# A change to a kernel

A Trainium2 kernel in raw Bass. Each change is traced through the code before it is run; then its result is given, and at the end why.

## The inputs

From the reference program:

~~~python
kernel_name = 'mk_gnn_resnorm_d2_gnn_r32_2d070c'
~~~

The reference program's inputs, by name, type and shape:

~~~text
x: float32 [3125, 64]
src: int32 [53125]
dst: int32 [53125]
edge_attr_3: float32 [53125, 3]
edge_attr_64: float32 [53125, 64]
L0_gnn_W: float32 [8, 64, 64]
L0_gnn_root: float32 [64, 64]
L0_gnn_gamma: float32 [64]
L0_gnn_beta: float32 [64]
L1_gnn_W1: float32 [64, 128]
L1_gnn_b1: float32 [128]
L1_gnn_W2: float32 [128, 64]
L1_gnn_b2: float32 [64]
L1_gnn_bn_gamma: float32 [64]
L1_gnn_bn_beta: float32 [64]
~~~

## The kernel

This version passes the check below. Parts that the changes do not touch are left out, as marked.

~~~python
from contextlib import ExitStack
import concourse.bass as bass
from concourse import mybir
F32 = mybir.dt.float32
I32 = mybir.dt.int32
U8 = mybir.dt.uint8
F8 = mybir.dt.float8e4
BF16 = mybir.dt.bfloat16
ALU = mybir.AluOpType
ACT = mybir.ActivationFunctionType
AX = mybir.AxisListType
def gnn_two_layers(nc, x, src, dst, ea3, ea64, wk_d, root_d, gamma0, beta0,
                   w1_d, b1_d, w2_d, b2_d, gamma1, beta1, out):
    P = 128
    N, C = x.shape
    E = src.shape[0]
    NK = wk_d.shape[0]
    HID = w1_d.shape[1]
    D = ea3.shape[1]
    SLOTS = 4
    CH = 8
# ... lines 22 to 27 stand in the diff
    ZW = KIN * WIN
    RW = CH * WIN
    NR = -(-(N + WIN) // RW)
    NPAD = NR * RW
    PN = 125
    NT = N // PN
    TPB = 7
    NB = -(-NT // TPB)
    FULL = E // P
    REST = E - FULL * P
    BLK = -(-T // P)
    LASTROWS = FULL - (BLK - 1) * P
# ... lines 40 to 46 stand in the diff
    HIGH_BITS = -0x0F0F0F10
    COUNT_SCALE = 512.0
    NOWHERE = -8192.0
    MAGIC = 12582912.0
    EPS = 1e-5
    assert N == PN * NT and NB <= 4 and BLK == 4 and D == 3 and NK == 8 and NAB == 7
    assert 0 <= LASTROWS < TB and P == 2 * C and HID == P and FULL == T - 1
    ctx = ExitStack()
    with ctx:
        def sb(name, shape, dt=F32):
            return ctx.enter_context(nc.sbuf_tensor(name, shape, dt))
        def sem(name):
# ... lines 59 to 74 stand in the diff
        ends = [sum(sizes[:n + 1]) for n in range(len(sizes))]
        lead = NT * NA // 4 - ends[-1]
        (ea3_rows, src_rows_f, dst_rows_f, w_lohi, w_pair, real, missed, missed2, srcf, srcj, steps_bad,
         src_rows, dst_rows, xt) = (
# ... lines 79 to 82 left out
        src_rows = src_rows.bitcast(I32).rearrange("p (b e) -> p b e", b=BLK)
        dst_rows = dst_rows.bitcast(I32).rearrange("p (b e) -> p b e", b=BLK)
        w_lohi = w_lohi.rearrange("p (d t s) -> p d t s", d=D, s=2)
        w_pair = w_pair.rearrange("p (t s) -> p t s", s=4)
        whot = sb("whot", [P, 2, CH, ZW])
# ... lines 88 to 94 stand in the diff
        xt = xt[0:C, :]
        hid = rows[:, :, :, :].rearrange("p s t c -> p (s t c)")[:, 0:N]
        xroot = u[0:PN, 0:NT * C].rearrange("p (t c) -> p t c", c=C)
        ident = sb("ident", [P, P])
        ones = sb("ones", [P, P])
        iota_i = sb("iota_i", [P, PAIRS], I32)
        iota_f = sb("iota_f", [P, RW])
        wk = sb("wk", [C, NK, C])
# ... lines 103 to 106 left out
        vecs = sb("vecs", [PN, 5, C])
        h = pair[0:PN, :, :, :].rearrange("p s t w -> p (s t w)").bitcast(F32)[:, 0:NT * C].rearrange(
            "p (t c) -> p t c", c=C)
# ... lines 110 to 116 stand in the diff
        std = sb("std", [PN, C])
        scale = sb("scale", [PN, C])
        ln_sum = sb("ln_sum", [PN, NT])
        ln_mean = sb("ln_mean", [PN, NT])
# ... lines 121 to 128 stand in the diff
        fb_idx = sb("fb_idx", [P, 1], I32)
        fb_rel = sb("fb_rel", [P, 2])
        fb_hot = sb("fb_hot", [P, RW])
        fb_whot = rows[:, 1, :, :].rearrange("p t c -> p (t c)")[:, 0:CH * ZW].rearrange(
            "p (t k w) -> p t k w", k=KIN, w=WIN)
        table = basis[0:PN, :, :].rearrange("p t k -> p (t k)").bitcast(BF16)[:, 0:NT * SPLIT * C].rearrange(
            "p (t c) -> p t c", c=SPLIT * C)
        x1_dram = nc.dram_tensor("x1_scratch", (N, C), F32).ap()
        ps = ctx.enter_context(nc.psum_tensor("ps", [P, 8, 512], F32))
        z_ps, t_ps, m_ps = ps[:, 0:2, :], ps[:, 2:4, :], ps[:, 4:4 + MB, :]
        iota_ps = ps[:, 7, 0:PAIRS]
        hot_ps = ps[:, 7, 304:304 + RW]
        pads_set = sem("pads_set")
# ... lines 142 to 148 stand in the diff
        src_col_ready, dst_col_ready, basis_in = sem("src_col_ready"), sem("dst_col_ready"), sem("basis_in")
        base_ready = sem("base_ready")
        base_spread, missed_ready, missed_summed, flag_ready = (
            sem("base_spread"), sem("missed_ready"), sem("missed_summed"), sem("flag_ready"))
        over_ready, over_summed, over_flag_ready = sem("over_ready"), sem("over_summed"), sem("over_flag_ready")
        xt_turned, xt_ready, xroot_done, xroot_ready = (
            sem("xt_turned"), sem("xt_ready"), sem("xroot_done"), sem("xroot_ready"))
        idx_ready = sem("idx_ready")
        begun = sem("begun")
        gathered = [sem(f"gathered{s}") for s in range(SLOTS)]
# ... lines 159 to 167 stand in the diff
        fb_idx_ready = [sem("fb0_idx_ready"), sem("fb1_idx_ready")]
        fb_w, fb_t = [sem("fb0_w"), sem("fb1_w")], [sem("fb0_t"), sem("fb1_t")]
        fb_step, fb_added = [sem("fb0_step"), sem("fb1_step")], [sem("fb0_added"), sem("fb1_added")]
# ... lines 171 to 199 left out
        def _(sp):
            sp.wait_ge(pads_set, 3)
            def load_rows(tile, d, loaded, per):
                lead = (BLK - 1) * P * P
                view = d if per == 1 else d.rearrange("e d -> (e d)")
# ... lines 205 to 208 left out
                sp.dma_start(tile[LASTROWS:LASTROWS + 1, BLK - 1, 0:REST * per],
                             view[FULL * P * per:E * per].rearrange("(r k) -> r k", r=1)).then_inc(loaded, 16)
# ... lines 211 to 215 left out
            sp.dma_start(wk[:, :, :], wk_d.rearrange("k i o -> i k o")).then_inc(weights_loaded, 16)
# ... lines 217 to 223 left out
            def load_ea(c, s):
                sp.wait_ge(z_done, c * 2 + 2)
                sp.dma_start(rows[:, s, :, C:P], ea64_full[:, bass.ds(c * CH, CH), :]).then_inc(ea_loaded[s], 16)
            with sp.Fori(0, NCH // SLOTS - 1) as i:
                for s in range(SLOTS):
                    load_ea(i * SLOTS + s, s)
            for s in range(SLOTS - 1):
                load_ea(NCH - SLOTS + s, s)
            sp.wait_ge(z_done, NCH * 2)
            sp.dma_start(rows[0:REST, SLOTS - 1, CH - 1, C:P], ea64[FULL * P:E, :]).then_inc(ea_rest_loaded, 16)
            sp.wait_ge(ea_rest_loaded, 16)
            sp.dma_start(rows[:, SLOTS - 1, 0:CH - 1, C:P], ea64_full[:, FULL - CH + 1:FULL, :]).then_inc(
                ea_loaded[SLOTS - 1], 16)
            sp.wait_ge(flag_ready, 1)
            flag = sp.value_load(missed_any[0:1, 0:1], min_val=0, max_val=1 << 30)
            with sp.If(flag > 0):
                sp.wait_ge(agg_done, 1)
                with sp.Fori(0, FULL) as t:
                    sp.wait_ge(fb_added[0], t * NR + 1)
                    sp.dma_start(rows[:, 0, 0, C:P], ea64[bass.ds(t * P, P), :]).then_inc(fb_ea, 16)
                sp.wait_ge(fb_added[0], FULL * NR + 1)
                sp.dma_start(rows[0:REST, 0, 0, C:P], ea64[FULL * P:E, :]).then_inc(fb_ea, 16)
            for b in range(NB):
                ts = bank_tiles(b)
                sp.wait_ge(out_ready, b + 1)
                sp.dma_start(node_major(out)[:, ts[0]:ts[-1] + 1, :],
                             res[:, ts[0]:ts[-1] + 1, :]).then_inc(out_stored, 16)
            sp.wait_ge(out_stored, 16 * NB)
        @block.gpsimd
        def _(pool):
            nc.gpsimd.memset(ident[:, :], 0.0).then_inc(pool_step, 1)
            nc.gpsimd.iota(iota_i[:, :], pattern=[[1, PAIRS]], base=0, channel_multiplier=0).then_inc(iota_ready, 1)
# ... lines 256 to 273 stand in the diff
                    pool.wait_ge(fb_added[layer], t * NR + 1)
                    pool.sem_inc(begun, 1)
                    pool.indirect_dma_start(
                        rows[:, 0, 0, 0:C], None, of,
                        bass.IndirectOffsetOnAxis(ap=fb_idx[:, 0:1], axis=0)).then_inc(fb_fetched[layer], 16)
            pool.wait_ge(flag_ready, 1)
            flag = pool.value_load(missed_any[0:1, 0:1], min_val=0, max_val=1 << 30)
# ... lines 281 to 284 left out
            flag1 = pool.value_load(missed_any[0:1, 1:2], min_val=0, max_val=1 << 30)
# ... lines 286 to 289 left out
        def _(pe):
            pe.wait_ge(ident_ready, 1)
            def turn_rows(dstp, rows_of, turned):
                for b in range(BLK):
                    n = P if b < BLK - 1 else TB
                    last = nc.tensor.transpose(dstp[:, b * P:b * P + n], rows_of(b)[0:n, :], ident[0:n, 0:n])
# ... lines 296 to 303 left out
            nc.tensor.matmul(ps[:, 6, 0:T], ones[0:1, :], base_f[0:1, 0:T], start=True, stop=True)
            nc.tensor.matmul(ps[:, 4, 0:T], ones[0:1, :], base_f[0:1, 1:T + 1],
# ... lines 306 to 310 left out
            nc.tensor.matmul(ps[0:1, 5, 0:1], missed_row[:, 0:1], ones[:, 0:1],
                             start=True, stop=True).then_inc(missed_summed, 1)
            pe.wait_ge(x_loaded, 16)
            for g in range(-(-NT // 4)):
                if g >= 2:
                    pe.wait_ge(xt_ready, g - 1)
                for j in range(4 * g, min(4 * g + 4, NT)):
                    last = nc.tensor.transpose(t_ps[0:C, g % 2, (j % 4) * PN:(j % 4 + 1) * PN],
                                               x_nm[:, j, :], ident[0:PN, 0:PN])
                last.then_inc(xt_turned, 1)
            pe.wait_ge(xt_ready, -(-NT // 4))
            pe.wait_ge(basis_in, 1)
            pe.wait_ge(weights_loaded, 96)
            for b in range(NB):
                for j in bank_tiles(b):
                    last = nc.tensor.matmul(ps[0:PN, b, (j % TPB) * C:(j % TPB + 1) * C],
                                            xt[:, j * PN:(j + 1) * PN], root[:, :], start=True, stop=True)
# ... lines 328 to 386 stand in the diff
                with pe.Fori(0, T) as t:
                    with pe.Fori(0, NR) as r:
                        n = t * NR + r
# ... lines 390 to 392 left out
                        for half in range(2):
                            last = nc.tensor.matmul(
                                z_ps[:, half, 0:CH // 2 * ZW], rows[:, 0, 0, :],
                                fb_whot[:, half * (CH // 2):(half + 1) * (CH // 2), :, :].rearrange(
                                    "p w k n -> p (w k n)"), start=True, stop=True)
# ... lines 398 to 404 stand in the diff
                    at = (j % TPB) * (C + 1)
                    last = nc.tensor.transpose(ps[0:PN, b, at:at + C + 1],
                                               agg[0:C + 1, 0, j * PN:(j + 1) * PN], ident[0:C + 1, 0:C + 1])
                last.then_inc(turned0, 1)
            def batch_sums(layer):
                for n, (wait, ready) in enumerate(((h_summed, sums_ready), (sq_summed, vars_ready))):
                    for b in range(NB):
                        pe.wait_ge(wait[layer], b + 1)
                        last = nc.tensor.matmul(ps[0:PN, 6 + n, 0:C], ones[0:PN, 0:PN], bank_sums[:, n, b, :],
                                                start=(b == 0), stop=(b == NB - 1))
                    last.then_inc(ready[layer], 1)
            batch_sums(0)
            def adj_part(b, j):
                return adj8[0:PN, j, b * AB:min((b + 1) * AB, N)]
            def sum_part(b, low):
                return ps[low:low + C, b, 0:min(AB, N - b * AB)]
            for tb in range(NB):
                pe.wait_ge(table_ready, tb + 1)
                for j in bank_tiles(tb):
                    for b in range(NAB):
                        nc.tensor.matmul(ps[:, b, 0:min(AB, N - b * AB)], table[:, j, 0:P], adj_part(b, j),
                                         start=(j == 0), stop=False, skip_group_check=True)
            pe.wait_ge(over_ready, 1)
            nc.tensor.matmul(ps[0:1, 7, 0:1], missed_row[:, 0:1], ones[:, 0:1], start=True, stop=False)
            nc.tensor.matmul(ps[0:1, 7, 0:1], over_row[:, 0:1], ones[0:PN, 0:1],
# ... lines 430 to 436 left out
            flag1 = pe.value_load(missed_any[0:1, 1:2], min_val=0, max_val=1 << 30)
            with pe.If(flag1 > 0):
                with pe.Fori(0, T) as t:
                    with pe.Fori(0, NR) as r:
# ... lines 441 to 443 left out
                        nc.tensor.matmul(ps[0:C, 7, 0:RW], rows[:, 0, 0, 0:C], fb_hot[:, :],
                                         start=True, stop=True).then_inc(fb_t[1], 1)
            def hid_bank(b):
                return (7, 0)[b % 2]
            for b in range(NAB):
                n = min(AB, N - b * AB)
# ... lines 450 to 455 left out
            for b in range(NB):
                for j in bank_tiles(b):
                    pe.wait_ge(hid_ready, j // 4 + 1)
                    last = nc.tensor.matmul(ps[0:PN, 1 + b, (j % TPB) * C:(j % TPB + 1) * C],
                                            hid[:, j * PN:(j + 1) * PN], w2[:, :], start=True, stop=True)
                last.then_inc(h1_ps_ready, 1)
# ... lines 462 to 472 stand in the diff
                nc.scalar.copy(xt[:, 4 * g * PN:4 * g * PN + n], t_ps[0:C, g % 2, 0:n]).then_inc(xt_ready, 1)
            act.wait_ge(xroot_done, 1)
            for b in range(NB):
                ts = bank_tiles(b)
                last = nc.scalar.copy(xroot[:, ts[0]:ts[-1] + 1, :],
# ... lines 478 to 513 stand in the diff
                    nc.scalar.copy(fb_idx[:, 0:1], src_col[:, bass.ds(t, 1)]).then_inc(fb_idx_ready[layer], 1)
                    if layer == 0:
                        with act.Fori(0, NR) as r:
                            n = t * NR + r
                            act.wait_ge(fb_z, n + 1)
# ... lines 519 to 525 stand in the diff
            with act.If(flag > 0):
                act.wait_ge(agg_done, 1)
                copy_fb_idx(0)
            def batch_and_layer_norm(layer):
                for b in range(NB):
                    ts = bank_tiles(b)
                    act.wait_ge(centred[layer], b + 1)
                    nc.scalar.activation(sq[:, ts[0]:ts[-1] + 1, :], h[:, ts[0]:ts[-1] + 1, :],
# ... lines 534 to 536 left out
                if layer == 0:
                    for b in range(NB):
                        ts = bank_tiles(b)
                        act.wait_ge(y_ready, b + 1)
                        nc.scalar.activation(sq[:, ts[0]:ts[-1] + 1, :], h[:, ts[0]:ts[-1] + 1, :],
                                             ACT.Exp).then_inc(exp_ready, 1)
                for b in range(NB):
                    ts = bank_tiles(b)
                    act.wait_ge(ln_centred[layer], b + 1)
                    nc.scalar.activation(sq[:, ts[0]:ts[-1] + 1, :], h[:, ts[0]:ts[-1] + 1, :],
# ... lines 547 to 551 left out
            flag1 = act.value_load(missed_any[0:1, 1:2], min_val=0, max_val=1 << 30)
            with act.If(flag1 > 0):
                act.wait_ge(x1_ready, NB)
# ... lines 555 to 569 left out
        def _(dve):
            steps = [0]
            def then_wait(instruction):
                steps[0] += 1
                instruction.then_inc(dve_step, 1)
                dve.wait_ge(dve_step, steps[0])
# ... lines 576 to 578 left out
            nc.vector.memset(ones[:, :], 1.0).then_inc(ones_ready, 1)
            nc.vector.memset(base_f[0:1, T:T + 1], float(N))
            nc.vector.memset(fb_rel[:, :], 0.0).then_inc(z_done, 2 * SLOTS)
            nc.vector.memset(agg[:, :, :], 0.0)
# ... lines 583 to 589 left out
            nc.vector.tensor_copy(src_col[:, T:T + AHEAD * CH], ps[:, 4, 0:AHEAD * CH])
            nc.vector.tensor_copy(srcf[:, :], ps[:, 4, 0:T])
            nc.vector.tensor_copy(src_col[:, 0:T], ps[:, 4, 0:T]).then_inc(src_col_ready, 1)
            dve.wait_ge(dst_turned, 1)
            nc.vector.tensor_copy(base_f[0:1, 0:T], ps[0:1, 5, 0:T]).then_inc(base_ready, 1)
# ... lines 595 to 604 stand in the diff
            nc.vector.scalar_tensor_tensor(out=srcp[:, 0:T], in0=srcj[:, :], scalar=-float(PN), in1=srcf[:, :],
                                           op0=ALU.mult, op1=ALU.add)
# ... lines 607 to 609 left out
            then_wait(nc.vector.tensor_tensor(rel[:, 0:T], dst_col[:, :], ps[:, 6, 0:T], ALU.subtract))
            then_wait(nc.vector.scalar_tensor_tensor(out=comb[:, 0:T], in0=srcj[:, :], scalar=float(WIN),
                                                     in1=rel[:, 0:T], op0=ALU.mult, op1=ALU.add))
            then_wait(nc.vector.tensor_scalar(real[:, :], dst_col[:, :], 0.0, None, ALU.is_ge))
            nc.vector.scalar_tensor_tensor(out=missed[:, :], in0=rel[:, 0:T], scalar=0.0, in1=real[:, :],
# ... lines 615 to 620 stand in the diff
            then_wait(nc.vector.tensor_tensor(missed[0:1, :], missed[0:1, :], steps_bad[0:1, :], ALU.add))
            then_wait(nc.vector.tensor_tensor(missed[0:1, :], missed[0:1, :], srcf[0:1, :], ALU.add))
            then_wait(nc.vector.tensor_tensor(missed[0:1, 0:1], missed[0:1, 0:1], base_f[0:1, 0:1], ALU.add))
            nc.vector.reduce_sum(missed_row[:, :], missed[:, :], axis=AX.X).then_inc(missed_ready, 1)
# ... lines 625 to 632 left out
            then_wait(nc.vector.tensor_scalar(w_lohi[:, :, :, 0], w_lohi[:, :, :, 1], -1.0, 1.0, ALU.mult, ALU.add))
            for hi in range(2):
                last = nc.vector.tensor_tensor(w_pair[:, :, 2 * hi:2 * hi + 2], w_lohi[:, 0, :, :],
                                               w_lohi[:, 1, :, hi:hi + 1].to_broadcast([P, T, 2]), ALU.mult)
            then_wait(last)
            for hi in range(2):
                last = nc.vector.tensor_tensor(basis[:, 0:T, 4 * hi:4 * hi + 4], w_pair[:, :, :],
                                               w_lohi[:, 2, :, hi:hi + 1].to_broadcast([P, T, 4]), ALU.mult)
            then_wait(last)
            dve.wait_ge(iota_ready, 1)
            nc.vector.tensor_copy(iota_f[:, :], iota_i[:, 0:RW])
            then_wait(nc.vector.tensor_copy(iota_ps, iota_i[:, :]))
            def each(v, n):
# ... lines 646 to 714 stand in the diff
                with dve.Fori(0, NR) as r:
                    n = t * NR + r
                    dve.wait_ge(fb_step[layer], n + t + 1)
                    one_hot = nc.vector.tensor_scalar(fb_hot[:, :], iota_f[:, :], fb_rel[:, 0:1], None, ALU.is_equal)
                    one_hot.then_inc(fb_step[layer], 1)
                    dve.wait_ge(fb_step[layer], n + t + 2)
                    if layer == 0:
                        for w in range(CH):
                            last = nc.vector.tensor_tensor(
                                fb_whot[:, w, :, :],
                                fb_hot[:, w * WIN:(w + 1) * WIN].rearrange("p (a n) -> p a n", a=1
                                                                           ).to_broadcast([P, KIN, WIN]),
                                basis[:, bass.ds(t, 1), :].rearrange("p a k -> p k a").to_broadcast([P, KIN, WIN]),
# ... lines 728 to 731 left out
                    nc.vector.tensor_scalar(fb_rel[:, 0:1], fb_rel[:, 0:1], float(-RW), None, ALU.add)
                    dve.wait_ge(fb_t[layer], n + 1)
                    view = into(r)
                    nc.vector.tensor_tensor(view, view, of, ALU.add).then_inc(fb_added[layer], 1)
                    dve.wait_ge(fb_added[layer], n + 2)
            flag = dve.value_load(missed_any[0:1, 0:1], min_val=0, max_val=1 << 30)
            with dve.If(flag > 0):
                dve.wait_ge(agg_done, 1)
                nc.vector.memset(agg[:, :, :], 0.0).then_inc(fb_added[0], 1)
# ... lines 741 to 745 left out
            def tiles_of(a, b):
                ts = bank_tiles(b)
# ... lines 748 to 750 left out
            def per_node(v, b):
                ts = bank_tiles(b)
                return v[:, ts[0]:ts[-1] + 1].rearrange("p (t a) -> p t a", a=1).to_broadcast([PN, len(ts), C])
            def sum_tiles(of, n, b, done):
                nc.vector.tensor_reduce(bank_sums[:, n, b, :], tiles_of(of, b).rearrange("p t c -> p c t"),
                                        AX.X, ALU.add).then_inc(done, 1)
            def batch_norm(layer, gamma, beta):
                dve.wait_ge(sums_ready[layer], 1)
                then_wait(nc.vector.tensor_scalar(mean[:, :], ps[0:PN, 6, 0:C], 1.0 / N, None, ALU.mult))
# ... lines 760 to 769 left out
                then_wait(nc.vector.reciprocal(std[:, :], std[:, :]))
                then_wait(nc.vector.tensor_tensor(scale[:, :], std[:, :], gamma, ALU.mult))
                for b in range(NB):
                    last = nc.vector.tensor_tensor(tiles_of(h, b), tiles_of(h, b), spread(scale[:, :], b), ALU.mult)
                then_wait(last)
# ... lines 775 to 778 left out
                if layer == 0:
                    dve.wait_ge(y_ready, NB)
                else:
                    then_wait(last)
            def layer_norm(layer, to, ready):
                for b in range(NB):
                    ts = bank_tiles(b)
                    last = nc.vector.tensor_reduce(ln_sum[:, ts[0]:ts[-1] + 1], tiles_of(h, b), AX.X, ALU.add)
                then_wait(last)
                then_wait(nc.vector.tensor_scalar(ln_mean[:, :], ln_sum[:, :], 1.0 / C, None, ALU.mult))
# ... lines 789 to 791 left out
                for b in range(NB):
                    ts = bank_tiles(b)
                    dve.wait_ge(ln_squared[layer], b + 1)
                    last = nc.vector.tensor_reduce(ln_sum[:, ts[0]:ts[-1] + 1], tiles_of(sq, b), AX.X, ALU.add)
                then_wait(last)
# ... lines 797 to 799 left out
                then_wait(nc.vector.reciprocal(ln_rstd[:, :], ln_std[:, :]))
                dve.wait_ge(ln_centred[layer], NB)
                for b in range(NB):
                    nc.vector.tensor_tensor(tiles_of(to, b), tiles_of(h, b), per_node(ln_rstd, b),
                                            ALU.mult).then_inc(ready, 1)
            for b in range(NB):
                ts = bank_tiles(b)
# ... lines 807 to 810 left out
                then_wait(nc.vector.tensor_scalar(inv, turned[:, :, C], 1.0, None, ALU.max))
                then_wait(nc.vector.reciprocal(inv, inv))
                then_wait(nc.vector.tensor_tensor(tiles_of(h, b), turned[:, :, 0:C], per_node(inv_cnt, b), ALU.mult))
# ... lines 814 to 822 left out
            then_wait(last)
# ... lines 824 to 827 left out
            then_wait(last)
            layer_norm(0, x1, x1_ready)
            dve.wait_ge(x1_ready, NB)
            for b in range(NB):
                for part in range(SPLIT):
                    left = x1 if part == 0 else sq
                    kept = tiles_of(table, b)[:, :, part * C:(part + 1) * C]
                    if part < SPLIT - 1:
                        then_wait(nc.vector.tensor_copy(kept, tiles_of(left, b)))
                        then_wait(nc.vector.tensor_tensor(tiles_of(sq, b), tiles_of(left, b), kept, ALU.subtract))
# ... lines 838 to 840 left out
            then_wait(nc.vector.tensor_tensor(over[:, :], words[:, 0, :], words[:, 1, :], ALU.bitwise_or))
            for j in range(2, NT):
                then_wait(nc.vector.tensor_tensor(over[:, :], over[:, :], words[:, j, :], ALU.bitwise_or))
            then_wait(nc.vector.tensor_scalar(over[:, :], over[:, :], HIGH_BITS, None, ALU.bitwise_and))
            then_wait(nc.vector.tensor_scalar(over_f[:, :], over[:, :], 0.0, None, ALU.not_equal))
            nc.vector.reduce_sum(over_row[:, :], over_f[:, :], axis=AX.X).then_inc(over_ready, 1)
# ... lines 847 to 857 left out
            for b in range(NAB):
                n = min(AB, N - b * AB)
                dve.wait_ge(adj_summed, b + 1)
                nc.vector.scalar_tensor_tensor(out=u[0:C, b * AB:b * AB + n], in0=ps[0:C, b, 0:n],
                                               scalar=COUNT_SCALE, in1=agg[0:C, 1, b * AB:b * AB + n],
                                               op0=ALU.mult, op1=ALU.add).then_inc(u_dve_ready, 1)
            for b in range(NB):
                ts = bank_tiles(b)
                dve.wait_ge(h1_ps_ready, b + 1)
                nc.vector.tensor_tensor(tiles_of(h, b),
                                        ps[0:PN, 1 + b, 0:len(ts) * C].rearrange("p (t c) -> p t c", c=C),
                                        spread(vecs[:, 2, :], b), ALU.add).then_inc(h_ready[1], 1)
# ... lines 870 to 874 left out
            then_wait(last)
# ... lines 876 to 878 left out
def kernel(**inputs):
# ... lines 880 to 884 left out
    for name in _INS:
        a = np.ascontiguousarray(inputs[name])
        arrays[f"in_{name}"] = a
        args.append(nc.dram_tensor(f"in_{name}", a.shape, mybir.dt.from_np(a.dtype), kind="ExternalInput").ap())
# ... lines 889 to 892 left out
~~~

## The check

Each version is built for the chip and then run in the instruction-level simulator with its race detector on. The run must end, and the outputs must be finite and agree with the reference within bounds. A version can fail by a data race, a semaphore race, a deadlock, NaN or inf, wrong values, a read of memory that it has not written, or a refusal by the build. The simulator fills memory that was never written with NaN and refuses most reads of bytes that still belong to an earlier tile. The race detector takes semaphore waits and drains, with what follows from them, as order. Queue order serves between TensorE's matmuls and transposes, except in the row-tile case below; on another engine it does not order a compute instruction's write after an earlier compute instruction's read, whatever the distance. It also counts as data races, when nothing orders them, two engines on one PSUM bank and 32-partition quadrant, reads included; two matmuls from different row tiles of one tiling mode into one bank and quadrant; and two Pool instructions in which different Q7 cores both read or both write the same 16 partitions, the cores being counted from each operand's start partition. A wait on an engine's compute instruction covers its earlier compute instructions. Most reads of SBUF or PSUM bytes last written under another tensor's name are refused, padding included.

## Change 1, to the kernel above

~~~diff
--- before.py
+++ after.py
@@ -22,6 +22,8 @@
     T = -(-E // (P * CH * SLOTS)) * CH * SLOTS
     NCH = T // CH
     AHEAD = SLOTS
+    STEP = 2
+    IDXS = STEP * CH
     GATHERED = CH * 16
     WIN = 12
     KIN = NK + 1
@@ -40,7 +42,7 @@
     TB = T - (BLK - 1) * P
     PAIRS = NT * WIN
     NA = -(-(N + WIN) // 4) * 4
-    MB = 3
+    MB = 2
     AB = 4 * PN
     NAB = -(-N // AB)
     SPLIT = 3
@@ -59,16 +61,17 @@
             return ctx.enter_context(nc.semaphore(name))
         adj = sb("adj", [P, NT, NA], U8)
         src_col = sb("src_col", [P, T + AHEAD * CH], I32)
-        idx = sb("idx", [P, SLOTS, CH], I32)
+        idx = sb("idx", [P, AHEAD * CH], I32)
         dst_col = sb("dst_col", [P, T])
-        rel = sb("rel", [P, T + CH])
-        comb = sb("comb", [P, T + CH])
-        srcp = sb("srcp", [P, T + CH])
+        rel = sb("rel", [P, T + STEP * CH])
+        comb = sb("comb", [P, T + STEP * CH])
+        srcp = sb("srcp", [P, T + STEP * CH])
         missed_row = sb("missed_row", [P, 1])
         missed_any = sb("missed_any", [1, 2], I32)
         base_f = sb("base_f", [1, T + 1])
         base = sb("base", [1, T], I32)
-        basis = sb("basis", [P, T + CH, KIN])
+        turn = sb("turn", [1, T], I32)
+        basis = sb("basis", [P, T + STEP * CH, KIN])
         place = adj[:, :, :].rearrange("p t w -> p (t w)").bitcast(F32)
         sizes = [BLK * P * D, BLK * P, BLK * P, D * T * 2, T * 4, T, T, T, T, T, T,
                  BLK * P, BLK * P, N]
@@ -88,7 +91,7 @@
         ohp = sb("ohp", [P, 2, CH, PN], BF16)
         pair = sb("pair", [P, 2, CH, PAIRS], BF16)
         rows = sb("rows", [P, SLOTS, CH, P])
-        z_sb = sb("z_sb", [P, CH, KIN, WIN])
+        z_sb = sb("z_sb", [P, 2, CH, KIN, WIN])
         agg = sb("agg", [P, 2, NPAD])
         x_nm = sb("x_nm", [PN, NT, C])
         u = sb("u", [P, N])
@@ -110,7 +113,8 @@
         sq = whot[0:PN, :, :, :].rearrange("p s t w -> p (s t w)")[:, 0:NT * C].rearrange("p (t c) -> p t c", c=C)
         x1 = sb("x1", [PN, NT, C])
         res = xroot
-        bank_sums = sb("bank_sums", [PN, 2, NB, C])
+        bank_sums = z_sb[0:PN, :, :, :, :].rearrange("p b t k w -> p (b t k w)")[:, 0:2 * NB * C].rearrange(
+            "p (n b c) -> p n b c", n=2, b=NB)
         inv_cnt = sb("inv_cnt", [PN, NT])
         mean = sb("mean", [PN, C])
         var = sb("var", [PN, C])
@@ -121,8 +125,6 @@
         ln_var = sb("ln_var", [PN, NT])
         ln_std = sb("ln_std", [PN, NT])
         ln_rstd = sb("ln_rstd", [PN, NT])
-        shared = sb("shared", [PN, 2, NT], BF16)
-        ident_h = sb("ident_h", [PN, PN], BF16)
         over = h.rearrange("p t c -> p (t c)").bitcast(I32)[:, 0:NA // 4]
         over_f = sq.rearrange("p t c -> p (t c)")[:, 0:NA // 4]
         over_row = sb("over_row", [PN, 1])
@@ -142,7 +144,6 @@
         src_loaded, dst_loaded, ea3_loaded = sem("src_loaded"), sem("dst_loaded"), sem("ea3_loaded")
         x_loaded, weights_loaded, vecs_loaded = sem("x_loaded"), sem("weights_loaded"), sem("vecs_loaded")
         pool_step = sem("pool_step")
-        ident_h_ready = sem("ident_h_ready")
         ident_ready, iota_ready, ones_ready = sem("ident_ready"), sem("iota_ready"), sem("ones_ready")
         src_f_ready, dst_f_ready = sem("src_f_ready"), sem("dst_f_ready")
         src_turned, dst_turned, ea3_turned = sem("src_turned"), sem("dst_turned"), sem("ea3_turned")
@@ -159,9 +160,10 @@
         ea_loaded = [sem(f"ea_loaded{s}") for s in range(SLOTS)]
         ea_rest_loaded = sem("ea_rest_loaded")
         hot_ready, whot_ready, oh_ready = sem("hot_ready"), sem("whot_ready"), sem("oh_ready")
+        whot_used = sem("whot_used")
         z_done, zsb_ready = sem("z_done"), sem("zsb_ready")
-        t_ready, t_zeroed, added = sem("t_ready"), sem("t_zeroed"), sem("added")
-        m_ready, shared_ready = sem("m_ready"), sem("shared_ready")
+        t_ready, added = sem("t_ready"), sem("added")
+        m_ready = sem("m_ready")
         agg_done, adj_kept = sem("agg_done"), sem("adj_kept")
         fb_ea, fb_z, fb_zsb, fb_done = sem("fb_ea"), sem("fb_z"), sem("fb_zsb"), sem("fb_done")
         fb_fetched = [sem("fb0_fetched"), sem("fb1_fetched")]
@@ -256,18 +258,17 @@
             pool.wait_ge(pool_step, 1)
             nc.gpsimd.affine_select(out=ident[:, :], in_=ident[:, :], compare_op=ALU.not_equal, fill=1.0,
                                     base=0, pattern=[[-1, P]], channel_multiplier=1).then_inc(ident_ready, 1)
-            pool.wait_ge(ident_ready, 1)
-            nc.gpsimd.tensor_copy(ident_h[:, :], ident[0:PN, 0:PN]).then_inc(ident_h_ready, 1)
             with pool.Fori(0, NCH // SLOTS) as i:
                 for s in range(SLOTS):
                     c = i * SLOTS + s
-                    pool.wait_ge(idx_ready, c + 1)
+                    if s % STEP == 0:
+                        pool.wait_ge(idx_ready, i * (SLOTS // STEP) + (s // STEP + 1))
                     pool.wait_ge(z_done, c * 2 + 2)
                     pool.sem_inc(begun, 1)
                     for t in range(CH):
                         pool.indirect_dma_start(
                             rows[:, s, t, 0:C], None, x,
-                            bass.IndirectOffsetOnAxis(ap=idx[:, s, t:t + 1], axis=0)).then_inc(gathered[s], 16)
+                            bass.IndirectOffsetOnAxis(ap=idx[:, s * CH + t:s * CH + t + 1], axis=0)).then_inc(gathered[s], 16)
             def gather_again(of, layer):
                 with pool.Fori(0, T) as t:
                     pool.wait_ge(fb_idx_ready[layer], t + 1)
@@ -328,59 +329,75 @@
             last.then_inc(xroot_done, 1)
             pe.wait_ge(xroot_ready, 1)
             pe.wait_ge(flag_ready, 1)
-            def count_pairs(g):
-                c, t = g // CH, g % CH
-                pe.wait_ge(oh_ready, c * 2 + t // (CH // 2) + 1)
-                if g >= MB:
-                    pe.wait_ge(adj_kept, g - MB + 1)
-                last = nc.tensor.matmul(m_ps[0:PN, g % MB, 0:PAIRS], ohp[:, c % 2, t, :], pair[:, c % 2, t, :],
+            def count_pairs(c, t, par=0):
+                if t == 0:
+                    pe.wait_ge(oh_ready, c + 1)
+                pe.wait_ge(adj_kept, c * CH + (t + 1))
+                return nc.tensor.matmul(m_ps[0:PN, t % MB, 0:PAIRS], ohp[:, par, t, :], pair[:, par, t, :],
                                         start=True, stop=True)
-                if g == 0:
-                    last.then_inc(m_ready, 1)
-            def add_shared(g):
-                pe.wait_ge(shared_ready, g)
-                nc.tensor.matmul(m_ps[0:PN, g % MB, 0:PAIRS].rearrange("p (j w) -> p j w", w=WIN)[:, :, 0],
-                                 ident_h[:, :], shared[:, (g - 1) % 2, :], start=False, stop=True,
-                                 skip_group_check=True).then_inc(m_ready, 1)
-            def through_kernels(ts, z_of, ready):
-                nc.tensor.matmul(t_ps[0:C, ts, RW:2 * RW], ident[:, C:P], z_of[:, :, NK, :],
+            def carry_over(c, t, par):
+                at = pe.value_load(bass.AP(turn, offset=c * CH + t, ap=[[T, 1], [1, 1]]))
+                nc.tensor.matmul(
+                    m_ps[0:PN, (t + 1) % MB, 0:PAIRS].rearrange("p (j w) -> p j w", w=WIN)[:, :, 0],
+                    ohp[:, par, t, :],
+                    bass.AP(pair, offset=at + (par * CH + t) * PAIRS, ap=[[2 * CH * PAIRS, P], [WIN, NT]]),
+                    start=False, stop=True, skip_group_check=True).then_inc(m_ready, 1)
+            def sum_ea(par, z_of):
+                nc.tensor.matmul(t_ps[0:C, par, RW:2 * RW], ident[:, C:P], z_of[:, :, NK, :],
                                  start=True, stop=True)
-                for k in range(NK):
-                    last = nc.tensor.matmul(t_ps[0:C, ts, 0:RW], wk[:, k, :], z_of[0:C, :, k, :],
-                                            start=(k == 0), stop=(k == NK - 1))
-                last.then_inc(ready, 1)
-            def count_edges(ts, hot_of):
-                return nc.tensor.matmul(t_ps[C:P, ts, 0:RW], ones[:, 0:C], hot_of[:, :, NK * WIN:ZW],
+            def through_kernel(k, par, z_of):
+                return nc.tensor.matmul(t_ps[0:C, par, 0:RW], wk[:, k, :], z_of[0:C, :, k, :],
+                                        start=(k == 0), stop=(k == NK - 1))
+            def count_edges(par, hot_of):
+                return nc.tensor.matmul(t_ps[C:P, par, 0:RW], ones[:, 0:C], hot_of[:, :, NK * WIN:ZW],
                                         start=True, stop=True)
-            pe.wait_ge(ident_h_ready, 1)
-            pe.wait_ge(t_zeroed, 1)
-            count_pairs(0)
-            for c in range(NCH):
-                s = c % SLOTS
-                pe.wait_ge(gathered[s], (c // SLOTS + 1) * GATHERED)
-                pe.wait_ge(ea_loaded[s], (c // SLOTS + 1) * 16)
+            pe.wait_ge(t_ready, 2)
+            count_pairs(0, 0).then_inc(m_ready, 1)
+            def chunk(i, s, first=False):
+                c, par = i * SLOTS + s, s % 2
+                prev = 1 - par
+                z_prev = z_sb[:, prev, :, :, :]
+                pe.wait_ge(gathered[s], i * GATHERED + GATHERED)
+                pe.wait_ge(ea_loaded[s], i * 16 + 16)
                 pe.wait_ge(whot_ready, c + 1)
                 for t in range(CH):
-                    g = c * CH + t
+                    if t + 1 < CH:
+                        count_pairs(c, t + 1, par)
+                    else:
+                        count_pairs(i * SLOTS + (s + 1), 0, prev)
+                    carry_over(c, t, par)
                     half = t // (CH // 2)
-                    if g + 1 < T and (t > 0 or c == 0):
-                        count_pairs(g + 1)
-                    if t % (CH // 2) == 0 and c > 0:
-                        pe.wait_ge(zsb_ready, (c - 1) * 2 + half + 1)
+                    if t % (CH // 2) == 0:
+                        pe.wait_ge(zsb_ready, c * 2 + (half + 1))
                     at = (t % (CH // 2)) * ZW
-                    last = nc.tensor.matmul(z_ps[:, half, at:at + ZW], rows[:, s, t, :], whot[:, c % 2, t, :],
+                    last = nc.tensor.matmul(z_ps[:, half, at:at + ZW], rows[:, s, t, :], whot[:, par, t, :],
                                             start=True, stop=True)
                     if t % (CH // 2) == CH // 2 - 1:
                         last.then_inc(z_done, 1)
-                    if g + 1 < T:
-                        add_shared(g + 1)
-                if c + 1 < NCH:
-                    count_pairs((c + 1) * CH + 1)
-                if c >= 2:
-                    pe.wait_ge(added, (c - 1) * CH)
-                count_edges(c % 2, whot[:, c % 2, :, :])
-                pe.wait_ge(zsb_ready, c * 2 + 2)
-                through_kernels(c % 2, z_sb, t_ready)
+                    if not first:
+                        if t == 0:
+                            pe.wait_ge(added, c * CH)
+                            count_edges(prev, whot[:, prev, :, :]).then_inc(whot_used, 1)
+                        elif t == 1:
+                            pe.wait_ge(zsb_ready, c * 2 + 2)
+                            sum_ea(prev, z_prev)
+                        if t >= 1:
+                            for k in range(max(2 * t - 3, 0), min(2 * t - 1, NK)):
+                                last = through_kernel(k, prev, z_prev)
+                                if k == NK - 1:
+                                    last.then_inc(t_ready, 1)
+            for s in range(SLOTS):
+                chunk(0, s, first=(s == 0))
+            with pe.Fori(1, NCH // SLOTS) as i:
+                for s in range(SLOTS):
+                    chunk(i, s)
+            pe.wait_ge(added, NCH * CH)
+            count_edges(1, whot[:, 1, :, :]).then_inc(whot_used, 1)
+            pe.wait_ge(zsb_ready, NCH * 2 + 2)
+            sum_ea(1, z_sb[:, 1, :, :, :])
+            for k in range(NK):
+                last = through_kernel(k, 1, z_sb[:, 1, :, :, :])
+            last.then_inc(t_ready, 1)
             flag = pe.value_load(missed_any[0:1, 0:1], min_val=0, max_val=1 << 30)
             with pe.If(flag > 0):
                 pe.wait_ge(agg_done, 1)
@@ -398,7 +415,10 @@
                         last.then_inc(fb_z, 1)
                         pe.wait_ge(fb_zsb, n + 1)
                         count_edges(0, fb_whot[:, :, :, :].rearrange("p w k n -> p w (k n)"))
-                        through_kernels(0, z_sb, fb_t[0])
+                        sum_ea(0, z_sb[:, 0, :, :, :])
+                        for k in range(NK):
+                            last = through_kernel(k, 0, z_sb[:, 0, :, :, :])
+                        last.then_inc(fb_t[0], 1)
             pe.wait_ge(agg_done, 2)
             for b in range(NB):
                 for j in bank_tiles(b):
@@ -462,11 +482,12 @@
             batch_sums(1)
         @block.scalar
         def _(act):
-            def lay_out(c, s):
-                nc.scalar.copy(idx[:, s, :], src_col[:, c * CH:(c + 1) * CH]).then_inc(idx_ready, 1)
+            def lay_out(first, to):
+                nc.scalar.copy(bass.AP(idx, offset=to, ap=[[AHEAD * CH, P], [1, IDXS]]),
+                               src_col[:, bass.ds(first, IDXS)]).then_inc(idx_ready, 1)
             act.wait_ge(src_col_ready, 1)
-            for c in range(AHEAD):
-                nc.scalar.copy(idx[:, c, :], src_col[:, c * CH:(c + 1) * CH]).then_inc(idx_ready, 1)
+            for n in range(AHEAD // STEP):
+                lay_out(n * IDXS, n * IDXS)
             for g in range(-(-NT // 4)):
                 act.wait_ge(xt_turned, g + 1)
                 n = min(4, NT - 4 * g) * PN
@@ -478,36 +499,29 @@
                                       ps[0:PN, b, 0:len(ts) * C].rearrange("p (t c) -> p t c", c=C))
             last.then_inc(xroot_ready, 1)
             act.wait_ge(flag_ready, 1)
-            def keep_pairs(g):
-                start = starts[0]
-                counts = m_ps[0:PN, g % MB, 0:PAIRS]
-                if g + 1 < T:
-                    starts[0] = act.value_load(base[0:1, g + 1:g + 2])
-                act.wait_ge(m_ready, g + 1)
-                if g + 1 < T:
-                    turn = (starts[0] - start) & 15
-                    nc.scalar.copy(shared[:, g % 2, :], m_ps[0:PN, g % MB, bass.ds(turn, NT, WIN)]
-                                   ).then_inc(shared_ready, 1)
-                if g > 0:
-                    act.wait_ge(adj_kept, g)
-                nc.scalar.copy(adj[0:PN, :, bass.ds(start, WIN)],
-                               counts.rearrange("p (j w) -> p j w", w=WIN)).then_inc(adj_kept, 1)
-            def keep_z(c, half):
+            def keep_pairs(c, t):
+                start = act.value_load(bass.AP(base, offset=c * CH + t, ap=[[T, 1], [1, 1]]))
+                act.wait_ge(m_ready, c * CH + (t + 1))
+                act.wait_ge(adj_kept, c * CH + (t + MB))
+                nc.scalar.copy(bass.AP(adj, offset=start, ap=[[NT * NA, PN], [NA, NT], [1, WIN]]),
+                               m_ps[0:PN, t % MB, 0:PAIRS].rearrange("p (j w) -> p j w", w=WIN)
+                               ).then_inc(adj_kept, 1)
+            def keep_z(c, par, half):
+                if half == 0:
+                    act.wait_ge(t_ready, c + 1)
                 act.wait_ge(z_done, c * 2 + (2 * SLOTS + half + 1))
                 n = CH // 2
-                nc.scalar.copy(z_sb[:, half * n:(half + 1) * n, :, :],
+                nc.scalar.copy(z_sb[:, par, half * n:(half + 1) * n, :, :],
                                z_ps[:, half, 0:n * ZW].rearrange("p (w k n) -> p w k n", w=n, k=KIN)
                                ).then_inc(zsb_ready, 1)
-            starts = [act.value_load(base[0:1, 0:1])]
-            for c in range(NCH):
-                for t in range(CH // 2):
-                    keep_pairs(c * CH + t)
-                keep_z(c, 0)
-                if c + AHEAD < NCH:
-                    lay_out(c + AHEAD, c % SLOTS)
-                for t in range(CH // 2, CH):
-                    keep_pairs(c * CH + t)
-                keep_z(c, 1)
+            with act.Fori(0, NCH // STEP) as i:
+                for par in range(STEP):
+                    c = i * STEP + par
+                    for t in range(CH):
+                        keep_pairs(c, t)
+                        if t % (CH // 2) == CH // 2 - 1:
+                            keep_z(c, par, t // (CH // 2))
+                lay_out((i * STEP + AHEAD) * CH, (i & 1) * IDXS)
             def copy_fb_idx(layer):
                 with act.Fori(0, T) as t:
                     act.wait_ge(fb_added[layer], t * NR + 1)
@@ -519,7 +533,7 @@
                             for half in range(2):
                                 m = CH // 2
                                 last = nc.scalar.copy(
-                                    z_sb[:, half * m:(half + 1) * m, :, :],
+                                    z_sb[:, 0, half * m:(half + 1) * m, :, :],
                                     z_ps[:, half, 0:m * ZW].rearrange("p (w k n) -> p w k n", w=m, k=KIN))
                             last.then_inc(fb_zsb, 1)
             flag = act.value_load(missed_any[0:1, 0:1], min_val=0, max_val=1 << 30)
@@ -595,10 +609,10 @@
             nc.vector.tensor_copy(base[0:1, 0:T], ps[0:1, 5, 0:T])
             nc.vector.tensor_copy(dst_col[:, :], ps[:, 5, 0:T]).then_inc(dst_col_ready, 1)
             nc.vector.memset(basis[:, :, NK], 1.0)
-            nc.vector.memset(basis[:, T:T + CH, 0:NK], 0.0)
-            nc.vector.memset(comb[:, T:T + CH], -1.0)
-            nc.vector.memset(srcp[:, T:T + CH], 0.0)
-            nc.vector.memset(rel[:, T:T + CH], -1.0)
+            nc.vector.memset(basis[:, T:T + STEP * CH, 0:NK], 0.0)
+            nc.vector.memset(comb[:, T:T + STEP * CH], -1.0)
+            nc.vector.memset(srcp[:, T:T + STEP * CH], 0.0)
+            nc.vector.memset(rel[:, T:T + STEP * CH], -1.0)
             dve.wait_ge(src_col_ready, 1)
             then_wait(nc.vector.tensor_scalar(srcj[:, :], srcf[:, :], 1.0 / PN, -0.496, ALU.mult, ALU.add))
             then_wait(nc.vector.tensor_scalar(srcj[:, :], srcj[:, :], MAGIC, -MAGIC, ALU.add, ALU.add))
@@ -615,6 +629,7 @@
                                            op0=ALU.is_lt, op1=ALU.mult)
             nc.vector.tensor_tensor(missed2[:, :], dst_col[:, :], ps[:, 4, 0:T], ALU.is_gt)
             then_wait(nc.vector.tensor_tensor(srcf[0:1, :], base_f[0:1, 1:T + 1], base_f[0:1, 0:T], ALU.subtract))
+            then_wait(nc.vector.tensor_scalar(turn[0:1, :], srcf[0:1, :], 0.0, float(WIN - 1), ALU.max, ALU.min))
             then_wait(nc.vector.tensor_tensor(missed[:, :], missed[:, :], missed2[:, :], ALU.add))
             nc.vector.tensor_scalar(steps_bad[0:1, :], srcf[0:1, :], 1.0, None, ALU.is_lt)
             then_wait(nc.vector.tensor_scalar(srcf[0:1, :], srcf[0:1, :], float(WIN - 1), None, ALU.is_gt))
@@ -646,69 +661,59 @@
                 return v.rearrange("p (t a) -> p t a", a=1).to_broadcast([P, v.shape[-1], n])
             def iota_to(n, tiles):
                 return iota_ps[:, 0:n].rearrange("p (a w) -> p a w", a=1).to_broadcast([P, tiles, n])
-            def build_weights(c):
+            def build_weights(c, par):
                 hot = hot_ps.rearrange("p (t w) -> p t w", w=WIN)
-                ts = slice(c * CH, (c + 1) * CH)
-                if c > 0:
-                    dve.wait_ge(whot_ready, c)
-                nc.vector.tensor_tensor(hot, iota_to(WIN, CH), each(rel[:, ts], WIN), ALU.is_equal
+                dve.wait_ge(whot_ready, c)
+                nc.vector.tensor_tensor(hot, iota_to(WIN, CH), each(rel[:, bass.ds(c * CH, CH)], WIN), ALU.is_equal
                                         ).then_inc(hot_ready, 1)
-                if c >= 2:
-                    dve.wait_ge(t_ready, c - 1)
+                dve.wait_ge(whot_used, c)
                 dve.wait_ge(hot_ready, c + 1)
                 nc.vector.tensor_tensor(
-                    whot[:, c % 2, :, :].rearrange("p t (k w) -> p t k w", k=KIN),
+                    whot[:, par, :, :].rearrange("p t (k w) -> p t k w", k=KIN),
                     hot.rearrange("p t (a w) -> p t a w", a=1).to_broadcast([P, CH, KIN, WIN]),
-                    basis[:, ts, :].rearrange("p t (k a) -> p t k a", a=1).to_broadcast([P, CH, KIN, WIN]),
+                    basis[:, bass.ds(c * CH, CH), :].rearrange("p t (k a) -> p t k a", a=1
+                                                               ).to_broadcast([P, CH, KIN, WIN]),
                     ALU.mult).then_inc(whot_ready, 1)
-            def build_pairs(c, half):
+            def build_pairs(c, par, half):
                 n = CH // 2
-                ts = slice(c * CH + half * n, c * CH + (half + 1) * n)
-                if c >= 2:
-                    dve.wait_ge(m_ready, (c - 2) * CH + (half + 1) * n)
-                nc.vector.tensor_tensor(pair[:, c % 2, half * n:(half + 1) * n, :], iota_to(PAIRS, n),
-                                        each(comb[:, ts], PAIRS), ALU.is_equal)
-            def build_sources(c, half):
-                n = CH // 2
-                ts = slice(c * CH + half * n, c * CH + (half + 1) * n)
-                nc.vector.tensor_tensor(ohp[:, c % 2, half * n:(half + 1) * n, :], iota_to(PN, n),
-                                        each(srcp[:, ts], PN), ALU.is_equal).then_inc(oh_ready, 1)
-            def start_of(g):
-                return dve.value_load(base[0:1, g:g + 1])
-            def add_window(at, g):
-                c, t = g // CH, g % CH
-                view = agg[:, :, bass.ds(at, WIN)]
-                if g > 0:
-                    dve.wait_ge(added, g)
-                nc.vector.tensor_tensor(
-                    view, view, t_ps[:, c % 2, 0:2 * RW].rearrange("p (a w) -> p a w", a=2)[:, :, t * WIN:(t + 1) * WIN],
-                    ALU.add).then_inc(added, 1)
-            nc.vector.memset(fb_hot[:, :], 0.0)
+                nc.vector.tensor_tensor(pair[:, par, half * n:(half + 1) * n, :], iota_to(PAIRS, n),
+                                        each(comb[:, bass.ds(c * CH + half * n, n)], PAIRS), ALU.is_equal)
+            def build_sources(c, par):
+                nc.vector.tensor_tensor(ohp[:, par, :, :], iota_to(PN, CH), each(srcp[:, bass.ds(c * CH, CH)], PN),
+                                        ALU.is_equal).then_inc(oh_ready, 1)
+            def starts_of(c, ts):
+                return [dve.value_load(bass.AP(base, offset=c * CH + t, ap=[[T, 1], [1, 1]])) for t in ts]
+            def add_windows(c, par, at):
+                dve.wait_ge(t_ready, c + 3)
+                for t in range(CH):
+                    view = bass.AP(agg, offset=at[t], ap=[[2 * NPAD, P], [NPAD, 2], [1, WIN]])
+                    dve.wait_ge(added, c * CH + (t + 2 * CH))
+                    nc.vector.tensor_tensor(
+                        view, view, t_ps[:, par, 0:2 * RW].rearrange("p (a w) -> p a w", a=2)[:, :, t * WIN:(t + 1) * WIN],
+                        ALU.add).then_inc(added, 1)
+            nc.vector.memset(fb_hot[:, :], 0.0).then_inc(added, 2 * CH)
             dve.wait_ge(xroot_ready, 1)
-            nc.vector.memset(adj[0:PN, :, N:NA], 0)
-            nc.vector.memset(t_ps[:, :, :], 0.0).then_inc(t_zeroed, 1)
-            for c in range(NCH + 1):
-                if c < NCH:
-                    build_weights(c)
-                g = (c - 2) * CH
+            nc.vector.memset(adj[0:PN, :, N:NA], 0).then_inc(adj_kept, MB)
+            nc.vector.memset(fb_rel[:, :], 0.0).then_inc(zsb_ready, 2)
+            nc.vector.memset(over_row[:, :], 0.0).then_inc(whot_used, 1)
+            nc.vector.memset(t_ps, 0.0).then_inc(t_ready, 2)
+            for c in range(STEP):
                 for half in range(2):
-                    n = CH // 2
-                    if c < NCH:
-                        build_pairs(c, half)
-                    if c >= 2:
-                        at = [start_of(g + half * n + t) for t in range(n - 1)]
-                    if c < NCH:
-                        build_sources(c, half)
-                    if c >= 2:
-                        at.append(start_of(g + half * n + n - 1))
-                        dve.wait_ge(t_ready, c - 1)
-                        for t in range(n):
-                            add_window(at[t], g + half * n + t)
-            dve.wait_ge(t_ready, NCH)
-            for t in range(CH):
-                g = (NCH - 1) * CH + t
-                add_window(start_of(g), g)
-            dve.wait_ge(added, T)
+                    build_pairs(c, c, half)
+                build_sources(c, c)
+                build_weights(c, c)
+            with dve.Fori(0, NCH // STEP) as i:
+                for par in range(STEP):
+                    c, after = i * STEP + par, i * STEP + (par + STEP)
+                    dve.wait_ge(m_ready, c * CH + (CH + 1))
+                    for half in range(2):
+                        build_pairs(after, par, half)
+                    at = starts_of(c, range(CH // 2))
+                    build_sources(after, par)
+                    at += starts_of(c, range(CH // 2, CH))
+                    build_weights(after, par)
+                    add_windows(c, par, at)
+            dve.wait_ge(added, T + 2 * CH)
             dve.sem_inc(agg_done, 1)
             def all_ranges(t, layer, into, of):
                 nc.vector.tensor_copy(fb_rel[:, 0:1], dst_col[:, bass.ds(t, 1)]).then_inc(fb_step[layer], 1)
~~~

### Trace

1. Hunks in order.
- STEP=2 and IDXS=16 appear; MB goes 3→2, so m_ps is banks 4 and 5.
- idx becomes flat [P,32]; rel, comb, srcp and basis tails grow to T+16; `turn` [1,T] I32 is new.
- z_sb is doubled; bank_sums becomes a view of z_sb; shared, ident_h and their semaphores go, as does t_zeroed; whot_used is new.
- Pool: idx_ready waits per pair of chunks, flat idx slices.
- PE: count_pairs, carry_over (a register offset into pair), chunk pipeline in Fori, tail; the fallback uses z_sb[:,0].
- ACT: lay_out, keep_pairs and keep_z in Fori.
- DVE: tail memsets, the `turn` write, new builders, priming increments (added 16, adj_kept 2, zsb_ready 2, whot_used 1, t_ready 2), two chunks ahead.

2. Space. PN*NT with NAB=7 gives NT at least 25; BLK=4 and T a multiple of 32 give T at least 416. A larger NT does not fit beside the old buffers, so N=3125, T=416, NCH=52, NA=3140, NPAD=3168. Bytes per partition: adj 78500, src_col 1792, idx 128, dst_col 1664, rel+comb+srcp 5184, missed pair 12, base_f+base+turn 4996, basis 15552: 107828. whot 6912, ohp 4000, pair 9600, rows 16384, z_sb 6912, agg 25344: 176980. x_nm 6400, u 12500, ident+ones 1024, iotas 1584, weights about 3076, vecs 1280, x1 6400: 209244. Small ones about 2024: near 211268. The Trainium skill's SBUF page leaves about 208 KiB, 212992. Some allocations are unseen, yet about 1.7 KB remains with small padding. It fits by a narrow margin.

3. Pool and idx. The prologue lays out chunks 0..3, idx_ready=2. Pool at i=1, s=0 waits 3, given by ACT i=0, which writes chunks 4,5 at offset 0. Does that overwrite indices still in use? keep_z(1, half 1) waited z_done 12, and PE reached that after gathered[0] and gathered[1]. Last trip i=25: source (50+4)*8=432 to 448, the end of src_col. A chunk's gathered value is i*128+128, eight DMAs of 16.

4. m_ps banks. Tile g uses bank g%2, and `adj_kept, c*CH+(t+1)` is g+1; priming 2 plus tiles 0..g-2 kept gives g+1. Tile 2 waits 3, after tile 0 is kept. carry_over(g) writes the bank of tile g+1 and raises m_ready to g+2; the ACT reads tile g+1 only at that value, while the next writer of that bank is tile g+3. No engine shares a bank with another there.

5. Is the carried value right? `start=False` follows count_pairs(g+1) with `start=True` in that bank, so bits on all 300 columns are set and it adds. The old code copied kept column `turn` of tile g. Column 0 alone receives a carry, and a step below 1 is flagged by steps_bad, so with turn≥1 the raw product column equals the kept one. turn is clamped to 0..11; 11+24*12=299 stays in the row of 300. Operands are both bf16, K=128, output 125×25. A step above 11 is flagged as before.

6. turn on PE: written from srcf with then_wait, before srcf is overwritten, and before missed_ready. PE loads it after `pe.wait_ge(flag_ready, 1)`; the setter is unprinted but depends on missed_summed by its name and place.

7. pair and ohp reuse. DVE at c waits m_ready 8c+9, which is carry_over(8c+7), the last reader of chunk c. c=51: wait 417, and m_ready ends at 1+416=417. The build for chunks 52, 53 reads up to column 432, memset earlier. PE's extra count_pairs(52,0) waits oh_ready 53, posted at DVE c=50.

8. whot reuse. build_weights(c) waits whot_used c. count_edges of chunk k brings it to k+2, so c=2 needs chunk 0. It is issued on PE after all z matmuls of that chunk, which complete in program order. Can PE's increment stand in for DVE's first one at c=1? PE waited t_ready 2, posted after the over_row memset, so the DVE one is earlier.

9. z_ps and z_sb. Chunk c half h waits zsb_ready 2c+h+1: priming 2 plus 2(c-1)+h+1 copies, exact. keep_z(c) waits t_ready c+1, meaning chunk c-2 went through the kernels. Values for c=0,1 are 1 and 2, the priming. sum_ea waits 2c+2, both halves of c-1. The tail waits 106, and 2+104=106.

10. t_ps. For t=1..5 the k ranges are 0; 1,2; 3,4; 5,6; 7. sum_ea's `start=True` comes before k=0, and count_edges lands on partitions 64..127, other quadrants; nothing else starts a group in that bank while k accumulates. PE at chunk c waits added 8c, which is 16 plus windows through chunk c-3, the last user of that bank. DVE reads chunk c-2 in the other bank.

11. Deadlock. PE chunk c needs whot_ready c+1, from DVE c-2, which needs whot_used c, from PE chunk c-1 at t=0. DVE c-1 then needs t_ready c+2, from PE chunk c at t=5. PE up to t=5 needs tiles kept through 8c+4; ACT reaches tile 8c+4 after keep_z half 0, fed by PE t=3. PE t=7 needs tile 8c+6 kept, t=0 of the next chunk needs 8c+7, and t=1 needs the next chunk's tile 0, after z_done of t=7. At the end, build_weights(53) wants 53: 1 plus 52 count_edges, the last in the tail after added 416 = 16+8*50. No cycle.

12. ACT writes to adj: `adj_kept, c*CH+(t+MB)` orders overlapping windows and, at g=0, the DVE memset of N:NA. The AP rows 25*3140, 3140, 1 match adj. agg's AP matches 2*3168; its adds wait added g+16, exact, ending at 432.

13. Views later: bank_sums takes 512 of 1728 elements of z_sb, under the same tensor name. DVE writes it after t_ready 54, which covers PE's reads, and through zsb_ready ACT's copies. Against PE's reads, h over pair is covered by m_ready 417, sq over whot by t_ready 54. Later TensorE writes in bank 5 follow ACT increments later than keep_pairs.

14. Weighing. Nothing found fails. The riskiest new access is the PE read of pair at a loaded offset while DVE refills it; `dve.wait_ge(m_ready, c * CH + (CH + 1))` closes it. What remains is the tight SBUF total and whether the builder takes so many loaded registers inside loops. The forecast is a pass.

Verdict before the run: it passes the check (chance of passing: 83 in 100).

### Result

The version passed the check. It also gave the right result on a Trainium2 chip.

## Why change 1 passed

A near version failed with a data race:

~~~text
PsumBankConflict: PSUM bank conflict (core 0): DVE READ(ps) and the earlier PE WRITE(ps) both use PSUM bank 2, partitions 64-95, and nothing orders them: the earlier instruction is PE instruction #136 and engine DVE is only synchronized with PE instructions through #126.
Prior Instruction I-737 :  PE Matmult wait:S[added]>=16 out=[dt.float32@ps_set+263360:[[4096, 64], [1, 96]]] in=[dt.float32@whot_set+960:[[1728, 128], [108, 8], [1, 12]], dt.float32@ones_set:[[128, 128], [1, 64]]] start_tensor_calc=True stop_tensor_calc=True tile_size=(128, 64) tile_position=(0, 64)  update:S[whot_used]++1
[cut]
~~~

From that version to this one (the hunks that bear on the fault; 5 others are left out):

~~~diff
--- before.py
+++ after.py
@@ -138,6 +138,5 @@
         x1_dram = nc.dram_tensor("x1_scratch", (N, C), F32).ap()
         ps = ctx.enter_context(nc.psum_tensor("ps", [P, 8, 512], F32))
-        z_ps, t_ps, m_ps = ps[:, 0:2, :], ps[:, 2, 0:4 * RW].rearrange("p (b w) -> p b w", b=2), ps[:, 3:3 + MB, :]
-        turn_ps = ps[:, 2:4, :]
+        z_ps, t_ps, m_ps = ps[:, 0:2, :], ps[:, 2:4, :], ps[:, 4:4 + MB, :]
         iota_ps = ps[:, 7, 0:PAIRS]
         hot_ps = ps[:, 7, 304:304 + RW]
@@ -394,5 +393,5 @@
                     chunk(i, s)
             pe.wait_ge(added, NCH * CH)
-            count_edges(1, whot[:, 1, :, :])
+            count_edges(1, whot[:, 1, :, :]).then_inc(whot_used, 1)
             pe.wait_ge(zsb_ready, NCH * 2 + 2)
             sum_ea(1, z_sb[:, 1, :, :, :])
~~~

The easiest place to break is `t_ps`. In chunk `c` PE writes chunk c-1's sums after `pe.wait_ge(added, c * CH)`. Minus the 16 primed increments, that covers windows only through chunk c-3, so DVE may still be reading chunk c-2. What keeps the two apart is `z_ps, t_ps, m_ps = ps[:, 0:2, :], ps[:, 2:4, :], ps[:, 4:4 + MB, :]`: the two parities lie in banks 2 and 3.

The near version put both in bank 2 through `ps[:, 2, 0:4 * RW]`. Its message names I-737, whose `whot_set+960` is 864+96, parity 1, and whose wait is `added>=16`. That is `count_edges` for chunk 1, issued in chunk 2, and the primed 16 alone meets the wait. The DVE read is likely chunk 0's window add: other columns, same bank, partitions 64-95. The deciding rule is one bank and 32-partition quadrant for one engine at a time, from the message and the PSUM page; disjoint columns do not help.

The near version's tail `count_edges(1, whot[:, 1, :, :])` also lacked its increment. `whot_used` would end at 1+51=52 while `build_weights` for chunk 53 wants 53, likely a hang (not run). This version reaches 53.

The trace in hindsight. The forecast was right. Step 10 decided it: "DVE reads chunk c-2 in the other bank" is exactly what the near version lacked, though step 14 ranks the read of `pair` as riskier. Step 8's count of `whot_used` and step 11's 53 recount correctly, as do 417, 106, 54, 432 and the byte subtotals 107828, 176980 and 209244. Step 2 rested on allocations left out and on a guess that a larger NT would not fit; the pass settles only that the build found space. Step 6 rested on the unprinted setter of `flag_ready`, and step 13 on unquoted lines for later bank 5 writes. The pass also settles the doubt about loaded registers inside loops.

To carry over. When a double-buffered PSUM tile is written by TensorE one chunk ahead of VectorE's reads, check that the two buffers lie in different banks, since a wait counted for buffer reuse does not order accesses to the neighbouring buffer. With primed counters, also add up the final value against the last wait, drain tail included.
